# A change to a kernel

A Trainium2 kernel in Tile. Each change is traced through the code before it is run; then its result is given, and at the end why.

## The inputs

From the reference program:

~~~python
kernel_name = 'mk_adj_resnorm_d4_adj_512_0ef04c'
~~~

The reference program's inputs, by name, type and shape:

~~~text
x: float32 [128, 64, 512]
adj: float32 [128, 64, 64]
nodemask: bool [128, 64]
L0_gnn_W1: float32 [1024, 512]
L0_gnn_b1: float32 [1024]
L0_gnn_gamma: float32 [1024]
L0_gnn_beta: float32 [1024]
L0_gnn_W2: float32 [512, 1024]
L0_gnn_b2: float32 [512]
L1_gnn_w: float32 [512, 512]
L1_gnn_a: float32 [512]
L2_gnn_W1: float32 [512, 512]
L2_gnn_b1: float32 [512]
L2_gnn_W2: float32 [512, 512]
L2_gnn_b2: float32 [512]
L2_gnn_W3: float32 [512, 512]
L2_gnn_b3: float32 [512]
L3_gnn_W_qkv: float32 [512, 1536]
L3_gnn_W_out: float32 [512, 512]
L3_gnn_b_out: float32 [512]
~~~

## The kernel

This version passes the check below. Parts that the changes do not touch are left out, as marked.

~~~python
from contextlib import ExitStack, nullcontext
import concourse.bass as bass
import concourse.tile as tile
from concourse import mybir
from concourse.masks import make_identity
from concourse._compat import with_exitstack
FP = mybir.dt.float32
U8 = mybir.dt.uint8
AF = mybir.ActivationFunctionType
ALU = mybir.AluOpType
AX = mybir.AxisListType
P = 128
C = 64
D = 512
DH = 1024
HEADS = 8
G = 4
T = G * P
KD = D // P
Q = 256
EPS = 1e-5
BIG = 3.4028234663852886e38
LA = LD = LG = 0.33
B11, B21, B22, T1, T2, T3, T4 = range(7)
ORDER = (B11, T1, T2, B21, T3, B22, T4)
RING = 20
@with_exitstack
def kernel_body(
    ctx: ExitStack,
    tc: tile.TileContext,
    x: bass.AP,
    adj: bass.AP,
    adjT: bass.AP,
    mask_j: bass.AP,
    mask_i: bass.AP,
    mask_grp: bass.AP,
    mask_col: bass.AP,
# ... lines 38 to 55 left out
):
    nc = tc.nc
    NT = x.shape[0]
    NPAIR = NT // P
    NGRP = NPAIR // G
    SCALE = 64 ** -0.5
    const = ctx.enter_context(tc.tile_pool(name="const", bufs=1))
    wring = ctx.enter_context(tc.tile_pool(name="wring", bufs=RING))
    xp = ctx.enter_context(tc.tile_pool(name="xp", bufs=3))
    big = ctx.enter_context(tc.tile_pool(name="big", bufs=8))
    sp = ctx.enter_context(tc.tile_pool(name="sp", bufs=3))
    work = ctx.enter_context(tc.tile_pool(name="work", bufs=7))
    grp = ctx.enter_context(tc.tile_pool(name="grp", bufs=2))
    small = ctx.enter_context(tc.tile_pool(name="small", bufs=4))
    dram = ctx.enter_context(tc.tile_pool(name="dram", bufs=1, space=bass.MemoryType.DRAM))
    ps_acc = ctx.enter_context(tc.tile_pool(name="ps_acc", bufs=4, space=bass.MemoryType.PSUM))
    ps_gt = ctx.enter_context(tc.tile_pool(name="ps_gt", bufs=4, space=bass.MemoryType.PSUM))
    ident = const.tile([P, P], FP, name="ident")
    make_identity(nc, ident)
    identc = const.tile([P, C], FP, name="identc")
    nc.vector.tensor_add(identc, ident[:, 0:C], ident[:, C:P])
    bones = const.tile([P, 2, C], FP, name="bones")
    nc.vector.memset(bones, 0.0)
    nc.vector.memset(bones[0:C, 0, :], 1.0)
    nc.vector.memset(bones[C:P, 1, :], 1.0)
    ones = const.tile([P, P], FP, name="ones")
    nc.vector.memset(ones, 1.0)
    eps_t = const.tile([P, 1], FP, name="eps_t")
    nc.vector.memset(eps_t, EPS)
    def in_turn(*engines):
        stack = ExitStack()
        for e in engines:
            stack.enter_context(tc.issue_after(
                next(i for i in reversed(nc.cur_bb.bb.instructions) if i.engine == e)
            ))
        return stack
    PE, DVE, ACT, POOL, SP = (
        getattr(mybir.EngineType, n) for n in ("PE", "DVE", "Activation", "Pool", "SP")
    )
    def load_group(q):
        g0 = q * 2 * G
        xg = xp.tile([P, G, D], FP, name=f"x_{q}", tag="x")
        xsrc = x[q * T : (q + 1) * T, :].rearrange("(p t) d -> t p d", t=P)
        if q == 0:
            nc.scalar.dma_start(out=xg[:, 0:2], in_=xsrc[:, 0:2])
        atc = grp.tile([P, G, C], FP, name=f"atc_{q}", tag="atc", bufs=3)
        nc.sync.dma_start(out=atc, in_=adjT[g0 : g0 + 2 * G].rearrange("(p g) e i -> (g e) p i", g=2))
        if q == 0:
            nc.sync.dma_start(out=xg[:, 2:4], in_=xsrc[:, 2:4])
        adn = grp.tile([P, G, C], FP, name=f"adn_{q}", tag="adn", bufs=2)
        nc.sync.dma_start(out=adn, in_=adj[g0 : g0 + 2 * G].rearrange("(p g) i e -> (g i) p e", g=2))
        g = dict(q=q, atc=atc, adn=adn, x=xg)
        if q > 0:
            wb = grp.tile([P, G, C], FP, name=f"wb_{q}", tag="wb", bufs=1)
            for h in range(2):
                nc.sync.dma_start(
                    out=wb[h * C : (h + 1) * C],
                    in_=adj[g0 : g0 + 2 * G, 0, :].rearrange("(p g) e -> g p e", g=2)[h].partition_broadcast(C),
                )
            nc.sync.dma_start(out=xg, in_=xsrc)
            g["wb"] = wb
            load_atx(g)
            load_masks(g)
        return g
    def load_atx(g):
        g0 = g["q"] * 2 * G
        atx = grp.tile([P, 2, C], FP, name=f"atx_{g['q']}", tag="atx", bufs=3)
        for h in range(2):
            nc.sync.dma_start(
                out=atx[h * C : (h + 1) * C],
                in_=adjT[g0 : g0 + 2 * G].rearrange("(a z) e i -> z e a i", z=4)[1 + h],
            )
        g["atx"] = atx
    def load_masks(g):
        q = g["q"]
        mj = grp.tile([P, 2, 2, C], U8, name=f"mj_{q}", tag="mj", bufs=3)
        for p in range(2):
            nc.sync.dma_start(
                out=mj[p * C : (p + 1) * C].rearrange("p a g j -> p (a g j)"),
                in_=mask_j[p, q * 2 * P : (q + 1) * 2 * P].partition_broadcast(C),
            )
        mr = grp.tile([P, G, C], U8, name=f"mr_{q}", tag="mr", bufs=3)
        for h in range(2):
            nc.sync.dma_start(
                out=mr[h * C : (h + 1) * C].rearrange("p a i -> p (a i)"),
                in_=mask_grp[h, q * G * C : (q + 1) * G * C].partition_broadcast(C),
            )
        g["mj"], g["mr"] = mj, mr
    first = load_group(0)
    def load_row(src, n, name):
        t = const.tile([P, n], FP, name=name)
        nc.gpsimd.dma_start(out=t, in_=src.partition_broadcast(P))
        return t
    def load_col(src, n, name):
        t = const.tile([P, n], FP, name=name)
        nc.gpsimd.dma_start(out=t, in_=src.rearrange("(c p) -> p c", p=P))
        return t
    b1_bc = load_row(b1, DH, "b1_bc")
    ga_col = load_col(gamma, DH // P, "ga_col")
    be_col = load_col(beta, DH // P, "be_col")
    b2_bc = load_row(b2, D, "b2_bc")
    gb1_col = load_col(gb1, KD, "gb1_col")
    gb2_col = load_col(gb2, KD, "gb2_col")
    gb3_bc = load_row(gb3, D, "gb3_bc")
    bo_bc = load_row(bout, D, "bo_bc")
    wa_bc = const.tile([P, D], FP, name="wa_bc")
    bw_bc = const.tile([P, D], FP, name="bw_bc")
    mcol8 = const.tile([P, NPAIR], U8, name="mcol8")
    nc.gpsimd.dma_start(out=mcol8, in_=mask_col)
    mcol = const.tile([P, NPAIR], FP, name="mcol")
    nc.vector.tensor_copy(mcol, mcol8)
    mi8 = const.tile([P, NPAIR], U8, name="mi8")
    nc.gpsimd.dma_start(out=mi8, in_=mask_i)
    mi = const.tile([P, NPAIR], FP, name="mi")
    nc.vector.tensor_copy(mi, mi8)
    class Weight:
        def __init__(self, src, col0, name, halves=1, scaled=False):
            self.src, self.col0, self.name, self.halves, self.scaled = src, col0, name, halves, scaled
            self.kept = []
        def quad_src(self, u, k, n):
            r0, c0 = (u * 2 + k) * 2 * P, self.col0 + n * Q
            return self.src[r0 : r0 + 2 * P, c0 : c0 + Q].rearrange("(c p) n -> p c n", p=P)
        def tile(self, what, q, u):
            return wring.tile([P, 2, Q], FP, name=f"{self.name}{what}_{q}_{u}", tag="wq")
        def load(self, q, what, u):
            t = self.tile(f"w{what}", q, u)
            if what < 3 and not self.scaled:
                k, n = ((0, 0), (1, 0), (1, 1))[what]
                nc.sync.dma_start(out=t, in_=self.quad_src(u, k, n))
            else:
                nc.sync.dma_start(out=t, in_=self.kept[u][what])
            return t
        def load_quads(self):
            quads = []
            for u in range(self.halves):
                b = {}
                for k, n in ((0, 0), (0, 1), (1, 1), (1, 0)):
                    b[k, n] = self.tile(f"b{k}{n}", 0, u)
                    nc.sync.dma_start(out=b[k, n], in_=self.quad_src(u, k, n))
                quads.append(b)
            return quads
        def make(self, quads, engine):
            got = [[None] * self.halves for _ in range(7)]
            to_keep = []
            for u, b in enumerate(quads):
                t1, t2, t3, t4 = (self.tile(f"t{n}", 0, u) for n in range(1, 5))
# ... lines 202 to 208 left out
                for what, t in (whole | made if self.scaled else made).items():
                    kept[what] = dram.tile([P, 2, Q], FP, name=f"{self.name}k{what}_{u}", tag=f"{self.name}k{what}_{u}")
# ... lines 211 to 218 left out
        def load_raw(self):
            self.raw = []
            for u in range(self.halves):
                t = big.tile([P, 4, 2, Q], FP, name=f"{self.name}r_{u}", tag="big")
                for n, (k, m) in enumerate(((0, 0), (0, 1), (1, 1), (1, 0))):
                    nc.sync.dma_start(out=t[:, n], in_=self.quad_src(u, k, m))
                self.raw.append(t)
        def scale(self):
            quads = []
            for u, raw in enumerate(self.raw):
                s = big.tile([P, 4, 2, Q], FP, name=f"{self.name}s_{u}", tag="big")
                b = {}
                for n, (k, m) in enumerate(((0, 0), (0, 1), (1, 1), (1, 0))):
                    for c in range(2):
                        f = (u * 2 + k) * 2 + c
                        nc.scalar.mul(s[:, n, c], raw[:, n, c], ga_col[:, f : f + 1])
                    b[k, m] = s[:, n]
                quads.append(b)
            return quads
        def beta_times(self):
            bb = sp.tile([P, DH // P, P], FP, name="bb", tag="s")
            nc.gpsimd.tensor_copy(bb, be_col.unsqueeze(2).to_broadcast([P, DH // P, P]))
            ps = ps_gt.tile([P, 2, Q], FP, name="bwps", tag="gt")
            for n in range(2):
                for c in range(DH // P):
                    u, k, kc = c // 4, c // 2 % 2, c % 2
                    nc.tensor.matmul(
                        ps[:, n, :], bb[:, c, :], self.raw[u][:, ((0, 1), (3, 2))[k][n], kc, :],
                        start=(c == 0 and n == 0), stop=(c == DH // P - 1), skip_group_check=True,
                    )
            nc.scalar.copy(bw_bc, ps.rearrange("p n f -> p (n f)"))
    w_1 = [Weight(W1T, n * D, f"w1{'ab'[n]}") for n in range(2)]
    w_2 = Weight(W2T, 0, "w2", halves=2, scaled=True)
    w_g = [Weight(t, 0, f"gw{'abc'[n]}") for n, t in enumerate((gW1, gW2, gW3))]
    w_q, w_k, w_v = (Weight(Wqkv, n * D, f"w{'qkv'[n]}") for n in range(3))
    w_o = Weight(Wout, 0, "wo")
    w_l1 = Weight(w, 0, "w")
    class Stream:
        def __init__(self, uses):
            self.todo = []
            for wt, q in uses:
                if q == 0:
                    self.todo.append((wt, q, None, 8 * wt.halves))
                else:
                    self.todo += [(wt, q, what, wt.halves) for what in ORDER]
            self.here = {}
            self.held = 0
        def pump(self):
            while self.todo and self.held + self.todo[0][3] <= RING:
                wt, q, what, n = self.todo.pop(0)
                self.held += n
                if q > 0:
                    self.here[wt, q, what] = [wt.load(q, what, u) for u in range(wt.halves)]
                elif wt is w_1[0]:
                    quads = wt.load_quads()
                    with in_turn(DVE):
                        self.here[wt, q] = wt.make(quads, nc.vector)
                else:
                    self.here[wt, q] = wt.make(wt.scale() if wt.scaled else wt.load_quads(), nc.gpsimd)
        def take(self, wt, q, what):
            self.pump()
            if q > 0:
                return self.here.pop((wt, q, what))
            return self.here[wt, q][what]
        def done(self, wt, q, what):
            if q > 0:
                self.held -= wt.halves
            elif what == ORDER[-1]:
                self.held -= 8 * wt.halves
            self.pump()
    def load_wa():
        a_bc = work.tile([P, D], FP, name="a_bc", tag="w")
        nc.gpsimd.dma_start(out=a_bc, in_=a.partition_broadcast(P))
        wr = []
        for c in range(KD):
            t = work.tile([P, D], FP, name=f"wr_{c}", tag="w")
            nc.sync.dma_start(out=t, in_=w[c * P : (c + 1) * P, :])
            wr.append(t)
        return a_bc, wr
    def make_wa(a_bc, wr):
        wa_col = small.tile([P, KD], FP, name="wa_col", tag="wa_col", bufs=1)
        for c in range(KD):
            nc.vector.scalar_tensor_tensor(
                wr[c], wr[c], 1.0, a_bc, ALU.mult, ALU.mult, accum_out=wa_col[:, c : c + 1]
            )
        dg = work.tile([P, KD, P], FP, name="wa_diag", tag="w")
        for c in range(KD):
            nc.vector.tensor_scalar_mul(dg[:, c, :], ident, wa_col[:, c : c + 1])
        return dg
    def spread_wa(dg):
        ps = ps_gt.tile([P, D], FP, name="wa_ps", tag="gt")
        nc.tensor.matmul(ps, ones, dg.rearrange("p c d -> p (c d)"), start=True, stop=True)
        nc.scalar.copy(wa_bc, ps)
    def bcast(t, n):
        return t.unsqueeze(2).to_broadcast([P, n, C])
    def row2(t, c0):
        return t[:, c0 : c0 + Q].unsqueeze(1).to_broadcast([P, 2, Q])
    def rstd(mv, n, key):
        rs = small.tile([P, n], FP, name=f"rs_{key}", tag="rs")
        nc.scalar.activation(rs, mv[:, :, 1], AF.Sqrt, bias=eps_t)
        nc.vector.reciprocal(rs, rs)
        return rs
    def layer_norm(xg, key):
        mv = small.tile([P, G, 2], FP, name=f"mv_{key}", tag="mv")
        for p in range(G):
            st = small.tile([P, 6], FP, name=f"st_{key}_{p}", tag="st")
            nc.vector.bn_stats(st, xg[:, p, :])
            nc.vector.bn_aggr(mv[:, p, :], st)
        rs = rstd(mv, G, key)
        for p in range(G):
            nc.vector.tensor_scalar(
                xg[:, p, :], xg[:, p, :], mv[:, p, 0:1], rs[:, p : p + 1], ALU.subtract, ALU.mult
            )
    def graph_T(src, mat, dst, duo, key):
        ps = [ps_gt.tile([P, 4, 2, C], FP, name=f"gt_{key}_{duo}_{g}", tag="gt") for g in range(2)]
        for c in range(4):
            for p in range(2):
                for f in range(2):
                    for g in range(2):
                        rows, c0 = slice(g * C, (g + 1) * C), c * P + f * C
                        nc.tensor.matmul(
                            ps[g][f * C : (f + 1) * C, c, p, :],
                            src(2 * duo + p)[rows, c0 : c0 + C],
                            mat[rows, 2 * duo + p, :],
                            start=True, stop=True,
                        )
        o = dst[:, :, duo * Q : (duo + 1) * Q].rearrange("p c (a g i) -> p c a g i", a=2, g=2)
        for g in range(2):
            nc.scalar.copy(o[:, :, :, g, :], ps[g])
    last_add = {}
    def behind(key):
        return tc.issue_after(last_add[key]) if key in last_add else nullcontext()
    class Left:
        def __init__(self, key):
            self.key = key
            self.t = big.tile([P, KD, T], FP, name=f"aT_{key}", tag="big")
        def quad(self, m, k):
            return self.t[:, 2 * k : 2 * k + 2, m * Q : (m + 1) * Q]
        def sums(self):
            s = sp.tile([P, 3, 2, Q], FP, name=f"s_{self.key}", tag="s")
            s1, s2, s4 = (s[:, n] for n in range(3))
            s3 = self.quad(1, 0)
            nc.vector.tensor_add(s1, s3, self.quad(1, 1))
            nc.vector.tensor_sub(s2, s1, self.quad(0, 0))
            nc.vector.tensor_sub(s3, self.quad(0, 0), s3)
            nc.vector.tensor_sub(s4, self.quad(0, 1), s2)
            self.left = {
                B11: self.quad(0, 0), B21: self.quad(0, 1), B22: s4, T4: self.quad(1, 1),
                T1: s1, T2: s2, T3: s3,
            }
            return self
    def product(acc, lefts, wt_q, what, first, last, flipped):
        ws = stream.take(*wt_q, what)
        n_k = 2 * len(lefts)
# ... lines 373 to 385 left out
    def multiply(lefts, wt_q, dst, key, flipped=False, res=None, stops=(3,)):
        acc = [ps_acc.tile([P, 2, Q], FP, name=f"{n}_{key}", tag="acc") for n in "ab"]
        def snap(ps, m, n, what):
            t = work.tile([P, 2, Q], FP, name=f"{what}_{key}", tag="w")
            if res is None:
                nc.scalar.copy(t, ps)
            else:
                nc.vector.tensor_add(t, ps, res(m, n))
            return t
        pa, pc = acc
        product(pa, lefts, wt_q, B11, True, False, flipped)
        s1 = snap(pa, 0, 0, "u1")
        if 1 in stops:
            yield
        product(pc, lefts, wt_q, T1, True, False, flipped)
        s5 = snap(pc, 1, 1, "u5")
        product(pa, lefts, wt_q, T2, False, False, flipped)
        s2 = snap(pa, 0, 1, "u2")
        if 3 in stops:
            yield
        pb = ps_acc.tile([P, 2, Q], FP, name=f"c_{key}", tag="acc")
        product(pb, lefts, wt_q, B21, True, True, flipped)
        nc.vector.tensor_add(dst(0, 0), pb, s1)
        product(pa, lefts, wt_q, T3, False, False, flipped)
        nc.vector.tensor_add(dst(1, 1), pa, s5)
        if 5 in stops:
            yield
        product(pc, lefts, wt_q, B22, False, True, flipped)
        last_add[key] = nc.vector.tensor_add(dst(0, 1), pc, s2).ins
        product(pa, lefts, wt_q, T4, False, True, flipped)
        if res is None:
            nc.scalar.copy(dst(1, 0), pa)
        else:
            nc.vector.tensor_add(dst(1, 0), pa, res(1, 0))
    def whole(gen):
        for _ in gen:
            pass
    def nat(t):
        return lambda m, n: t[:, 2 * m : 2 * m + 2, n * Q : (n + 1) * Q]
    def turned(t):
        return lambda m, n: t[:, 2 * n : 2 * n + 2, m * Q : (m + 1) * Q]
    def prepare(g):
        q, atc, adn = g["q"], g["atc"], g["adn"]
        ht = grp.tile([P, G, C], FP, name=f"ht_{q}", tag="ht", bufs=1)
        nc.vector.tensor_scalar(ht, atc, 0.0, None, ALU.not_equal)
        db = small.tile([P, 2, G], FP, name=f"db_{q}", tag="db")
        nc.vector.reduce_sum(db[:, 1], ht, axis=AX.X)
        hn = grp.tile([P, 2, G, C], FP, name=f"hn_{q}", tag="hn", bufs=1)
        deg = small.tile([P, G], FP, name=f"deg_{q}", tag="deg")
        rowsum = small.tile([P, G], FP, name=f"rowsum_{q}", tag="rowsum")
        def by_rows():
            nc.vector.tensor_scalar(hn[:, 0], adn, 0.0, None, ALU.not_equal)
            nc.vector.reduce_sum(deg, hn[:, 0], axis=AX.X)
            nc.vector.reduce_sum(rowsum, adn, axis=AX.X)
        if q == 0:
            d_ps = [ps_gt.tile([P, G], FP, name=f"dps_{q}_{h}", tag="gt") for h in range(2)]
            for p in range(G):
                for h in range(2):
                    rows = slice(h * C, (h + 1) * C)
                    nc.tensor.matmul(
                        d_ps[h][rows, p : p + 1], ht[rows, p, :], atc[rows, p, 0:1], start=True, stop=True
                    )
            for h in range(2):
                rows = slice(h * C, (h + 1) * C)
                nc.vector.tensor_copy(db[rows, 0], d_ps[h][rows])
        else:
            by_rows()
            nc.vector.tensor_mul(hn[:, 1], hn[:, 0], g["wb"])
            nc.vector.reduce_sum(db[:, 0], hn[:, 1], axis=AX.X)
        gt0 = small.tile([P, 2, G], FP, name=f"gt0_{q}", tag="gt0")
        nc.vector.tensor_scalar(gt0, db, 0.0, None, ALU.is_gt)
        inv = small.tile([P, 2, G], FP, name=f"inv_{q}", tag="inv")
        nc.vector.tensor_mul(inv, db, gt0)
        nc.vector.tensor_sub(inv, inv, gt0)
        nc.vector.tensor_scalar_add(inv, inv, 1.0)
        nc.vector.reciprocal(inv, inv)
        nc.vector.tensor_mul(inv, inv, gt0)
        cs = small.tile([P, G], FP, name=f"cs_{q}", tag="cs")
        g["cs"], g["rowsum"] = cs, rowsum
        dg = grp.tile([P, G, C], FP, name=f"dg_{q}", tag="dg", bufs=1)
        nc.vector.tensor_mul(dg, identc.unsqueeze(1).to_broadcast([P, G, C]), bcast(inv[:, 0], G))
        hb = grp.tile([P, G, C], FP, name=f"hb_{q}", tag="hb", bufs=1)
        nc.vector.tensor_mul(hb, ht, bcast(inv[:, 1], G))
        yield
        rb_ps = ps_gt.tile([P, G, C], FP, name=f"rbps_{q}", tag="gt")
# ... lines 471 to 474 left out
        rb = grp.tile([P, G, C], FP, name=f"rb_{q}", tag="rb", bufs=1)
        nc.scalar.copy(rb, rb_ps)
        sm = grp.tile([P, G, C], FP, name=f"smat_{q}", tag="smat", bufs=2)
        s_ps = [ps_gt.tile([P, G, C], FP, name=f"sps_{q}_{h}", tag="gt") for h in range(2)]
# ... lines 479 to 491 left out
    def prepare_masks(g):
        q = g["q"]
        mj, mr = g["mj"], g["mr"]
        neg = grp.tile([P, 2, 2, C], FP, name=f"neg_{q}", tag="neg", bufs=1)
# ... lines 496 to 500 left out
        m2 = grp.tile([P, G, C], FP, name=f"m2_{q}", tag="m2", bufs=1)
        nc.vector.tensor_mul(m2, mr, bcast(mcol[:, q * G : (q + 1) * G], G))
        adt = grp.tile([P, G, C], FP, name=f"adt_{q}", tag="adt", bufs=1)
# ... lines 504 to 506 left out
        nc.vector.scalar_tensor_tensor(adt, g["atc"], LG / LA, adt, ALU.mult, ALU.add)
        nc.vector.tensor_mul(adt, adt, m2)
        g["neg"], g["adt"] = neg, adt
    def first_half(g):
        q, xg = g["q"], g["x"]
        pair = lambda p: xg[:, p, :]
        left = Left(f"l0_{q}")
        for duo in range(2):
            graph_T(pair, g["sm"], left.t, duo, f"l0_{q}")
        left.sums()
        yield "c1"
        h = [big.tile([P, 2, DH], FP, name=f"h_{q}_{m}", tag="big") for m in range(2)]
        for n in range(2):
            for i, _ in enumerate(multiply(
                [left], (w_1[n], q),
                lambda m, k: h[m][:, :, n * D + k * Q : n * D + (k + 1) * Q],
                f"l0w1{n}_{q}",
                res=lambda m, k: row2(b1_bc, n * D + k * Q),
                stops=(3, 5) if q == 1 and n == 0 else (3,),
            )):
                yield f"w1{'ab'[n]}{i + 1}"
            yield "w1" + "ab"[n]
            if n == 0:
                st = small.tile([P, G, 2, 6], FP, name=f"sth_{q}", tag="sth", bufs=2)
            with behind(f"l0w1{n}_{q}"):
                for m in range(2):
                    hn = h[m][:, :, n * D : (n + 1) * D]
                    nc.scalar.activation(hn, hn, AF.Relu)
                    for p in range(2):
                        nc.vector.bn_stats(st[:, 2 * m + p, n, :], hn[:, p, :])
            if n == 0:
                if q > 0:
                    with behind(f"l0w10_{q}"):
                        residual(g)
                yield "resid"
        for m in range(2):
            mv = small.tile([P, 2, 2], FP, name=f"mvh_{q}_{m}", tag="mvh")
            for p in range(2):
                nc.vector.bn_aggr(mv[:, p, :], st[:, 2 * m + p].rearrange("p c s -> p (c s)"))
            rs = rstd(mv, 2, f"h_{q}_{m}")
            for p in range(2):
                nc.vector.tensor_scalar(
                    h[m][:, p, :], h[m][:, p, :], mv[:, p, 0:1], rs[:, p : p + 1], ALU.subtract, ALU.mult
                )
        yield "lnh"
        lefts = [Left(f"l0h{u}_{q}") for u in range(2)]
        for duo in range(2):
            for u in range(2):
                graph_T(
                    lambda p: h[p // 2][:, p % 2, u * D : (u + 1) * D], g["sm"], lefts[u].t, duo, f"l0h{u}_{q}"
                )
            if duo == 0:
                yield "c2a"
        if q == 0:
            with in_turn(DVE):
                residual(g)
        for left in lefts:
            left.sums()
        yield "c2b"
        gen = multiply(lefts, (w_2, q), nat(xg), f"l0w2_{q}", res=nat(xg))
        next(gen)
        yield "w21"
        whole(gen)
        layer_norm(xg, f"l0_{q}")
        s4 = small.tile([P, G], FP, name=f"s4_{q}", tag="s4")
        for p in range(G):
            prod = work.tile([P, D], FP, name=f"xwa_{q}_{p}", tag="w")
            nc.vector.scalar_tensor_tensor(
                prod, xg[:, p, :], 1.0, wa_bc, ALU.mult, ALU.mult, accum_out=s4[:, p : p + 1]
            )
        e = grp.tile([P, G, C], FP, name=f"e_{q}", tag="e", bufs=1)
        nc.vector.tensor_mul(e, identc.unsqueeze(1).to_broadcast([P, G, C]), bcast(s4, G))
        yield "w2"
        ss = ps_gt.tile([P, G, C], FP, name=f"ss_{q}", tag="gt")
        nc.tensor.matmul(
            ss.rearrange("p a i -> p (a i)"), bones.rearrange("p g j -> p (g j)"),
            e.rearrange("p a i -> p (a i)"), start=True, stop=True,
        )
        t = grp.tile([P, G, C], FP, name=f"t_{q}", tag="t", bufs=1)
# ... lines 586 to 589 left out
        nc.vector.tensor_mul(t, t, g["atc"])
        yield "ss"
        den = ps_gt.tile([P, G, C], FP, name=f"den_{q}", tag="gt")
        nc.tensor.matmul(
            den.rearrange("p a i -> p (a i)"), bones.rearrange("p g j -> p (g j)"),
            t.rearrange("p a i -> p (a i)"), start=True, stop=True,
        )
        rd = grp.tile([P, G, C], FP, name=f"rd_{q}", tag="rd", bufs=1)
        nc.vector.reciprocal(rd, den)
        nc.vector.tensor_mul(t, t, rd)
        yield "den"
        left = Left(f"l1_{q}")
        for duo in range(2):
            graph_T(pair, t, left.t, duo, f"l1_{q}")
        left.sums()
        yield "c3"
        y = big.tile([P, G, D], FP, name=f"y_{q}", tag="big")
        for _ in multiply([left], (w_l1, q), nat(y), f"l1w_{q}"):
            yield "p1"
        for p in range(G):
            nc.vector.scalar_tensor_tensor(
                xg[:, p, :], y[:, p, :], g["rowsum"][:, p : p + 1], xg[:, p, :], ALU.mult, ALU.add
            )
        layer_norm(xg, f"l1_{q}")
        yield "p2"
    def residual(g):
        for p in range(G):
            nc.vector.scalar_tensor_tensor(
                g["x"][:, p, :], g["x"][:, p, :], 2.0, b2_bc, ALU.mult, ALU.add
            )
            nc.vector.scalar_tensor_tensor(
                g["x"][:, p, :], bw_bc, g["cs"][:, p : p + 1], g["x"][:, p, :], ALU.mult, ALU.add
            )
    def second_half(g):
        q, xg = g["q"], g["x"]
        pair = lambda p: xg[:, p, :]
        left = Left(f"l2_{q}")
# ... lines 627 to 631 left out
        for _ in multiply([left], (w_g[0], q), turned(h1.t), f"l2a_{q}", flipped=True):
# ... lines 633 to 637 left out
        g2 = big.tile([P, G, D], FP, name=f"g2_{q}", tag="big")
        for _ in multiply([h1], (w_g[1], q), nat(g2), f"l2b_{q}"):
# ... lines 640 to 647 left out
        for c2 in range(2):
            ps = [ps_gt.tile([P, 2, G, C], FP, name=f"gth2_{q}_{c2}_{h}", tag="gt") for h in range(2)]
# ... lines 650 to 668 left out
        g3 = big.tile([P, G, D], FP, name=f"g3_{q}", tag="big")
        for n, _ in enumerate(multiply([h2], (w_g[2], q), nat(g3), f"l2c_{q}", stops=(3, 5))):
            yield f"l2c{n + 1}"
        yield "l2c"
        for duo in range(2):
            ps = [ps_gt.tile([P, D], FP, name=f"agg_{q}_{duo}_{p}", tag="gt") for p in range(2)]
            for h in range(2):
                for p in range(2):
                    rows = slice(p * C, (p + 1) * C)
                    mat = g["atc"][rows, 2 * duo + p, :] if p == h else g["atx"][rows, duo, :]
                    nc.tensor.matmul(
                        ps[p][h * C : (h + 1) * C, :], mat, g3[rows, 2 * duo + h, :], start=True, stop=True
                    )
            for p in range(2):
                xr = xg[:, 2 * duo + p, :]
                nc.vector.tensor_add(xr, ps[p], xr)
        layer_norm(xg, f"l2_{q}")
        yield "agg"
        left = Left(f"xT_{q}")
        for duo in range(2):
            ps = [ps_gt.tile([P, KD, 2, C], FP, name=f"xtp_{q}_{duo}_{h}", tag="gt") for h in range(2)]
            for c in range(KD):
                for p in range(2):
                    for h in range(2):
                        rows = slice(h * C, (h + 1) * C)
                        nc.tensor.transpose(
                            ps[h][:, c, p, :], xg[rows, 2 * duo + p, c * P : (c + 1) * P], identc[rows]
                        )
            o = left.t[:, :, duo * Q : (duo + 1) * Q].rearrange("p c (a g i) -> p c a g i", a=2, g=2)
            for h in range(2):
                nc.scalar.copy(o[:, :, :, h, :], ps[h])
        left.sums()
        yield "xT"
        qT = big.tile([P, KD, T], FP, name=f"qT_{q}", tag="big")
        for _ in multiply([left], (w_q, q), turned(qT), f"q_{q}", flipped=True):
# ... lines 704 to 707 left out
        kT = big.tile([P, KD, T], FP, name=f"kT_{q}", tag="big")
        for _ in multiply([left], (w_k, q), turned(kT), f"k_{q}", flipped=True):
# ... lines 710 to 713 left out
        v = big.tile([P, G, D], FP, name=f"v_{q}", tag="big")
        for _ in multiply([left], (w_v, q), nat(v), f"v_{q}"):
# ... lines 716 to 725 left out
        yield "ptp"
        left = Left(f"oT_{q}")
        for duo in range(2):
            attend(g, duo, pts[duo], v, left)
        yield "pv"
        left.sums()
        yield "osum"
        for n, _ in enumerate(multiply([left], (w_o, q), nat(xg), f"wo_{q}", res=nat(xg), stops=(1, 3))):
            yield f"o{n + 1}"
        yield "o"
        with behind(f"q_{q + 1}"):
            layer_norm(xg, f"l3_{q}")
            nc.sync.dma_start(
                out=out[q * T : (q + 1) * T, :].rearrange("(p t) d -> t p d", t=P), in_=xg
            )
        yield "ln3"
    def scores(g, duo, qT, kT):
        q = g["q"]
        ps = [ps_gt.tile([P, 512], FP, name=f"dot_{q}_{duo}_{h2}", tag="gt") for h2 in range(2)]
        for hc in range(4):
            for gg in range(2):
                for p in range(2):
                    t0, c0 = (2 * duo + p) * P + gg * C, (2 * hc + gg) * C
                    for h2 in range(2):
                        rows = slice(h2 * C, (h2 + 1) * C)
                        nc.tensor.matmul(
                            ps[h2][p * C : (p + 1) * C, c0 : c0 + C],
                            qT[rows, hc, t0 : t0 + C],
                            kT[rows, hc, t0 : t0 + C],
                            start=True,
                            stop=True,
                        )
        ds = []
        for h2 in range(2):
            key = f"{q}_{duo}_{h2}"
            d = work.tile([P, 8, C], FP, name=f"sm_{key}", tag="w")
            nc.vector.scalar_tensor_tensor(
                d.rearrange("p (c g) j -> p c (g j)", g=2),
                ps[h2].rearrange("p (c t) -> p c t", c=4),
                SCALE,
                g["neg"][:, duo].rearrange("p g j -> p (g j)").unsqueeze(1).to_broadcast([P, 4, P]),
                ALU.mult,
                ALU.add,
            )
            ds.append(d)
        return ds
    def softmax(g, duo, ds, h2s):
        for h2 in h2s:
            d, key = ds[h2], f"{g['q']}_{duo}_{h2}"
            mx = small.tile([P, 8], FP, name=f"mx_{key}", tag="mx")
            nc.vector.reduce_max(mx, d, axis=AX.X)
            nc.vector.tensor_sub(d, d, bcast(mx, 8))
            nc.scalar.activation(d, d, AF.Exp)
            sm = small.tile([P, 8], FP, name=f"sum_{key}", tag="sum")
            nc.vector.reduce_sum(sm, d, axis=AX.X)
            nc.vector.reciprocal(sm, sm)
            nc.vector.tensor_mul(d, d, bcast(sm, 8))
    def turn_probs(g, duo, probs):
        q = g["q"]
        ps = [ps_gt.tile([P, HEADS, C], FP, name=f"ptp_{q}_{duo}_{p}", tag="gt") for p in range(2)]
# ... lines 786 to 794 left out
        for p in range(2):
            pt = work.tile([P, HEADS, C], FP, name=f"pt_{q}_{duo}_{p}", tag="w")
# ... lines 797 to 801 left out
    def attend(g, duo, pts, v, left):
        q = g["q"]
        ps = [ps_acc.tile([P, 4, 2, C], FP, name=f"pv_{q}_{duo}_{gg}", tag="acc") for gg in range(2)]
        for hc in range(4):
            for p in range(2):
                for h2 in range(2):
                    hd = 2 * hc + h2
                    for gg in range(2):
                        rows = slice(gg * C, (gg + 1) * C)
                        nc.tensor.matmul(
                            ps[gg][h2 * C : (h2 + 1) * C, hc, p, :],
                            v[rows, 2 * duo + p, hd * C : (hd + 1) * C],
                            pts[p][rows, h2 * 4 + hc, :],
                            start=True,
                            stop=True,
                        )
        o4 = left.t[:, :, duo * Q : (duo + 1) * Q].rearrange("p c (a g i) -> p c a g i", a=2, g=2)
        for gg in range(2):
            nc.scalar.mul(o4[:, :, :, gg, :], ps[gg], LA)
    start = """
        a0.c1 a0.w1a1 a0.w1a rows0 a0.resid a0.w1b1 wa a0.w1b a0.lnh bw a0.c2a a0.c2b rows1 a0.w21 prep1 a1.c1 a0.w2
        a1.w1a1 a1.w1a2 a0.ss a1.w1a a1.resid a0.den a0.c3 a0.p1 a0.p2 a1.w1b1 a1.w1b a1.lnh
    """.split()
    order = """
        t.v1 a.c1 t.v b.gt t.soft a.w1a1 a.w1a t.soft2 a.resid b.l2a1 b.l2a a.w1b1 t.ptp a.w1b t.pv a.lnh t.osum
        b.l2b1 a.c2a b.l2b a.c2b b.gb3 load a.w21 b.gh a.w2 rows b.l2c1 b.l2c2 a.ss b.l2c t.o1 a.den t.o2 a.c3 b.agg t.o
        a.p1 b.xT a.p2 b.q1 b.q t.ln3 b.k1 prep b.k b.dots
    """.split()
    lag = {"a": 0, "b": 1, "t": 2}
    todo = []
    for what in start:
        who, dot, name = what.partition(".")
        if dot:
            todo.append((who[0], int(who[1:]), name))
        elif what[-1].isdigit():
            todo.append((what[:-1], int(what[-1]), None))
        else:
            todo.append((what, 0, None))
    for step in range(1, NGRP + 2):
        for what in order:
            who, dot, name = what.partition(".")
            key = (who, step - lag[who], name) if dot else (what, step + 1, None)
            if 0 <= key[1] < NGRP and key not in todo:
                todo.append(key)
    used = {
        ("a", "w1a"): w_1[0], ("a", "w1b"): w_1[1], ("a", "w2"): w_2, ("a", "p2"): w_l1, ("b", "l2a"): w_g[0],
        ("b", "l2b"): w_g[1], ("b", "l2c"): w_g[2], ("b", "q"): w_q, ("b", "k"): w_k, ("t", "v"): w_v,
        ("t", "o"): w_o,
    }
    stream = Stream([(used[who, name], q) for who, q, name in todo if (who, name) in used])
    groups, gens, preps = {0: first}, {}, {0: prepare(first)}
    next(preps[0])
    next(preps[0])
    stream.pump()
    with in_turn(SP):
        w_2.load_raw()
        wa_parts = load_wa()
    with in_turn(SP):
        load_atx(first)
        load_masks(first)
        groups[1] = load_group(1)
    for n, (who, q, name) in enumerate(todo):
        with in_turn(PE) if n < len(start) else nullcontext():
            if who == "load":
                if q > 1:
                    groups[q] = load_group(q)
            elif who == "rows":
                if q > 0:
                    preps[q] = prepare(groups[q])
                with behind(f"l0w2_{q - 1}") if q > 1 else in_turn(DVE):
                    next(preps[q])
            elif who == "prep":
                next(preps[q])
            elif who == "wa":
                with in_turn(DVE):
                    wa_parts = make_wa(*wa_parts)
            elif who == "bw":
                w_2.beta_times()
                spread_wa(wa_parts)
            else:
                if ("a" if who == "a" else "b", q) not in gens:
                    gens["a" if who == "a" else "b", q] = (first_half if who == "a" else second_half)(groups[q])
                did = next(gens["a" if who == "a" else "b", q])
                assert did == name, (did, name)
def kernel(
    x, adj, nodemask, L0_gnn_W1, L0_gnn_b1, L0_gnn_gamma, L0_gnn_beta, L0_gnn_W2, L0_gnn_b2,
    L1_gnn_w, L1_gnn_a, L2_gnn_W1, L2_gnn_b1, L2_gnn_W2, L2_gnn_b2, L2_gnn_W3, L2_gnn_b3,
    L3_gnn_W_qkv, L3_gnn_W_out, L3_gnn_b_out,
):
# ... lines 891 to 893 left out
    N, C_, D_ = np.shape(x)
# ... lines 895 to 900 left out
        adj=adj,
        adjT=np.asarray(adj).transpose(0, 2, 1),
        mask_j=duos.transpose(1, 0, 2, 3).reshape(2, n_pair * C),
        mask_i=duos.transpose(1, 3, 0, 2).reshape(P, n_pair),
        mask_grp=mask.reshape(n_pair, 2, C).transpose(1, 0, 2).reshape(2, n_pair * C),
        mask_col=mask.reshape(n_pair, P).T,
# ... lines 907 to 911 left out
        b2=L0_gnn_b2,
# ... lines 913 to 915 left out
        gb1=L2_gnn_b1,
        gW2=L2_gnn_W2,
        gb2=L2_gnn_b2,
        gW3=L2_gnn_W3,
        gb3=L2_gnn_b3,
        Wqkv=wqkv.reshape(D, 3 * D),
        Wout=L3_gnn_W_out,
        bout=L3_gnn_b_out,
# ... lines 924 to 926 left out
    for name, v in ins.items():
        v = np.ascontiguousarray(v)
        arrays[f"in_{name}_dram"] = v
        args[name] = nc.dram_tensor(
            f"in_{name}_dram", v.shape, mybir.dt.from_np(v.dtype), kind="ExternalInput"
        ).ap()
    args["out"] = nc.dram_tensor("out_0_dram", (N * C, D), FP, kind="ExternalOutput").ap()
# ... lines 934 to 938 left out
~~~

## The check

Each version is built for the chip and then run in the instruction-level simulator with its race detector on. The run must end, and the outputs must be finite and agree with the reference within bounds. A version can fail by a data race, a semaphore race, a deadlock, NaN or inf, wrong values, a read of memory that it has not written, or a refusal by the build. The simulator fills memory that was never written with NaN and refuses most reads of bytes that still belong to an earlier tile. Tile gives a tile its slot at its first write; tiles of one tag take their slots in the order in which the code first writes them, while other ready work may be reordered; a deadlock over slots is found when the kernel is built.

## Change 1, to the kernel above

~~~diff
--- before.py
+++ after.py
@@ -20,6 +20,7 @@
 Q = 256
 EPS = 1e-5
 BIG = 3.4028234663852886e38
+TINY = 1.1754943508222875e-38
 LA = LD = LG = 0.33
 B11, B21, B22, T1, T2, T3, T4 = range(7)
 ORDER = (B11, T1, T2, B21, T3, B22, T4)
@@ -72,8 +73,6 @@
     ps_gt = ctx.enter_context(tc.tile_pool(name="ps_gt", bufs=4, space=bass.MemoryType.PSUM))
     ident = const.tile([P, P], FP, name="ident")
     make_identity(nc, ident)
-    identc = const.tile([P, C], FP, name="identc")
-    nc.vector.tensor_add(identc, ident[:, 0:C], ident[:, C:P])
     bones = const.tile([P, 2, C], FP, name="bones")
     nc.vector.memset(bones, 0.0)
     nc.vector.memset(bones[0:C, 0, :], 1.0)
@@ -82,6 +81,8 @@
     nc.vector.memset(ones, 1.0)
     eps_t = const.tile([P, 1], FP, name="eps_t")
     nc.vector.memset(eps_t, EPS)
+    identc = const.tile([P, C], FP, name="identc")
+    nc.vector.tensor_add(identc, ident[:, 0:C], ident[:, C:P])
     def in_turn(*engines):
         stack = ExitStack()
         for e in engines:
@@ -96,16 +97,14 @@
         g0 = q * 2 * G
         xg = xp.tile([P, G, D], FP, name=f"x_{q}", tag="x")
         xsrc = x[q * T : (q + 1) * T, :].rearrange("(p t) d -> t p d", t=P)
-        if q == 0:
-            nc.scalar.dma_start(out=xg[:, 0:2], in_=xsrc[:, 0:2])
         atc = grp.tile([P, G, C], FP, name=f"atc_{q}", tag="atc", bufs=3)
         nc.sync.dma_start(out=atc, in_=adjT[g0 : g0 + 2 * G].rearrange("(p g) e i -> (g e) p i", g=2))
+        g = dict(q=q, atc=atc, x=xg)
         if q == 0:
-            nc.sync.dma_start(out=xg[:, 2:4], in_=xsrc[:, 2:4])
-        adn = grp.tile([P, G, C], FP, name=f"adn_{q}", tag="adn", bufs=2)
-        nc.sync.dma_start(out=adn, in_=adj[g0 : g0 + 2 * G].rearrange("(p g) i e -> (g i) p e", g=2))
-        g = dict(q=q, atc=atc, adn=adn, x=xg)
-        if q > 0:
+            for m in range(2):
+                nc.sync.dma_start(out=xg[:, 2 * m : 2 * m + 2], in_=xsrc[:, 2 * m : 2 * m + 2])
+        else:
+            load_adn(g)
             wb = grp.tile([P, G, C], FP, name=f"wb_{q}", tag="wb", bufs=1)
             for h in range(2):
                 nc.sync.dma_start(
@@ -117,6 +116,10 @@
             load_atx(g)
             load_masks(g)
         return g
+    def load_adn(g):
+        g0 = g["q"] * 2 * G
+        g["adn"] = grp.tile([P, G, C], FP, name=f"adn_{g['q']}", tag="adn", bufs=2)
+        nc.sync.dma_start(out=g["adn"], in_=adj[g0 : g0 + 2 * G].rearrange("(p g) i e -> (g i) p e", g=2))
     def load_atx(g):
         g0 = g["q"] * 2 * G
         atx = grp.tile([P, 2, C], FP, name=f"atx_{g['q']}", tag="atx", bufs=3)
@@ -153,21 +156,15 @@
     b1_bc = load_row(b1, DH, "b1_bc")
     ga_col = load_col(gamma, DH // P, "ga_col")
     be_col = load_col(beta, DH // P, "be_col")
-    b2_bc = load_row(b2, D, "b2_bc")
-    gb1_col = load_col(gb1, KD, "gb1_col")
-    gb2_col = load_col(gb2, KD, "gb2_col")
-    gb3_bc = load_row(gb3, D, "gb3_bc")
-    bo_bc = load_row(bout, D, "bo_bc")
     wa_bc = const.tile([P, D], FP, name="wa_bc")
     bw_bc = const.tile([P, D], FP, name="bw_bc")
+    mcol = const.tile([P, NPAIR], FP, name="mcol")
+    mi = const.tile([P, NPAIR], FP, name="mi")
     mcol8 = const.tile([P, NPAIR], U8, name="mcol8")
-    nc.gpsimd.dma_start(out=mcol8, in_=mask_col)
-    mcol = const.tile([P, NPAIR], FP, name="mcol")
-    nc.vector.tensor_copy(mcol, mcol8)
     mi8 = const.tile([P, NPAIR], U8, name="mi8")
-    nc.gpsimd.dma_start(out=mi8, in_=mask_i)
-    mi = const.tile([P, NPAIR], FP, name="mi")
-    nc.vector.tensor_copy(mi, mi8)
+    def load_masks_cols():
+        nc.gpsimd.dma_start(out=mcol8, in_=mask_col)
+        nc.gpsimd.dma_start(out=mi8, in_=mask_i)
     class Weight:
         def __init__(self, src, col0, name, halves=1, scaled=False):
             self.src, self.col0, self.name, self.halves, self.scaled = src, col0, name, halves, scaled
@@ -246,7 +243,10 @@
                         ps[:, n, :], bb[:, c, :], self.raw[u][:, ((0, 1), (3, 2))[k][n], kc, :],
                         start=(c == 0 and n == 0), stop=(c == DH // P - 1), skip_group_check=True,
                     )
+                    if kc == 1 and k == 1 and not (n == 1 and u == 1):
+                        yield
             nc.scalar.copy(bw_bc, ps.rearrange("p n f -> p (n f)"))
+            yield
     w_1 = [Weight(W1T, n * D, f"w1{'ab'[n]}") for n in range(2)]
     w_2 = Weight(W2T, 0, "w2", halves=2, scaled=True)
     w_g = [Weight(t, 0, f"gw{'abc'[n]}") for n, t in enumerate((gW1, gW2, gW3))]
@@ -313,19 +313,19 @@
         return t.unsqueeze(2).to_broadcast([P, n, C])
     def row2(t, c0):
         return t[:, c0 : c0 + Q].unsqueeze(1).to_broadcast([P, 2, Q])
-    def rstd(mv, n, key):
+    def rstd(mv, n, key, at=slice(None)):
         rs = small.tile([P, n], FP, name=f"rs_{key}", tag="rs")
-        nc.scalar.activation(rs, mv[:, :, 1], AF.Sqrt, bias=eps_t)
-        nc.vector.reciprocal(rs, rs)
+        nc.scalar.activation(rs[:, at], mv[:, at, 1], AF.Sqrt, bias=eps_t)
+        nc.vector.reciprocal(rs[:, at], rs[:, at])
         return rs
-    def layer_norm(xg, key):
+    def layer_norm(xg, key, pairs=range(G)):
         mv = small.tile([P, G, 2], FP, name=f"mv_{key}", tag="mv")
-        for p in range(G):
+        for p in pairs:
             st = small.tile([P, 6], FP, name=f"st_{key}_{p}", tag="st")
             nc.vector.bn_stats(st, xg[:, p, :])
             nc.vector.bn_aggr(mv[:, p, :], st)
-        rs = rstd(mv, G, key)
-        for p in range(G):
+        rs = rstd(mv, G, key, slice(pairs[0], pairs[-1] + 1))
+        for p in pairs:
             nc.vector.tensor_scalar(
                 xg[:, p, :], xg[:, p, :], mv[:, p, 0:1], rs[:, p : p + 1], ALU.subtract, ALU.mult
             )
@@ -425,7 +425,7 @@
     def turned(t):
         return lambda m, n: t[:, 2 * n : 2 * n + 2, m * Q : (m + 1) * Q]
     def prepare(g):
-        q, atc, adn = g["q"], g["atc"], g["adn"]
+        q, atc = g["q"], g["atc"]
         ht = grp.tile([P, G, C], FP, name=f"ht_{q}", tag="ht", bufs=1)
         nc.vector.tensor_scalar(ht, atc, 0.0, None, ALU.not_equal)
         db = small.tile([P, 2, G], FP, name=f"db_{q}", tag="db")
@@ -434,9 +434,14 @@
         deg = small.tile([P, G], FP, name=f"deg_{q}", tag="deg")
         rowsum = small.tile([P, G], FP, name=f"rowsum_{q}", tag="rowsum")
         def by_rows():
-            nc.vector.tensor_scalar(hn[:, 0], adn, 0.0, None, ALU.not_equal)
+            nc.vector.tensor_scalar(hn[:, 0], g["adn"], 0.0, None, ALU.not_equal)
             nc.vector.reduce_sum(deg, hn[:, 0], axis=AX.X)
-            nc.vector.reduce_sum(rowsum, adn, axis=AX.X)
+            nc.vector.reduce_sum(rowsum, g["adn"], axis=AX.X)
+        inv = small.tile([P, 2, G], FP, name=f"inv_{q}", tag="inv")
+        def inverse(dst, src):
+            nc.vector.tensor_scalar_max(dst, src, TINY)
+            nc.vector.reciprocal(dst, dst)
+            nc.vector.scalar_tensor_tensor(dst, src, 0.0, dst, ALU.is_gt, ALU.mult)
         if q == 0:
             d_ps = [ps_gt.tile([P, G], FP, name=f"dps_{q}_{h}", tag="gt") for h in range(2)]
             for p in range(G):
@@ -445,21 +450,15 @@
                     nc.tensor.matmul(
                         d_ps[h][rows, p : p + 1], ht[rows, p, :], atc[rows, p, 0:1], start=True, stop=True
                     )
+            inverse(inv[:, 1], db[:, 1])
             for h in range(2):
                 rows = slice(h * C, (h + 1) * C)
-                nc.vector.tensor_copy(db[rows, 0], d_ps[h][rows])
+                inverse(inv[rows, 0], d_ps[h][rows])
         else:
             by_rows()
             nc.vector.tensor_mul(hn[:, 1], hn[:, 0], g["wb"])
             nc.vector.reduce_sum(db[:, 0], hn[:, 1], axis=AX.X)
-        gt0 = small.tile([P, 2, G], FP, name=f"gt0_{q}", tag="gt0")
-        nc.vector.tensor_scalar(gt0, db, 0.0, None, ALU.is_gt)
-        inv = small.tile([P, 2, G], FP, name=f"inv_{q}", tag="inv")
-        nc.vector.tensor_mul(inv, db, gt0)
-        nc.vector.tensor_sub(inv, inv, gt0)
-        nc.vector.tensor_scalar_add(inv, inv, 1.0)
-        nc.vector.reciprocal(inv, inv)
-        nc.vector.tensor_mul(inv, inv, gt0)
+            inverse(inv, db)
         cs = small.tile([P, G], FP, name=f"cs_{q}", tag="cs")
         g["cs"], g["rowsum"] = cs, rowsum
         dg = grp.tile([P, G, C], FP, name=f"dg_{q}", tag="dg", bufs=1)
@@ -517,11 +516,12 @@
         yield "c1"
         h = [big.tile([P, 2, DH], FP, name=f"h_{q}_{m}", tag="big") for m in range(2)]
         for n in range(2):
+            late = q == 0 and n == 0 or q == 1
             for i, _ in enumerate(multiply(
                 [left], (w_1[n], q),
                 lambda m, k: h[m][:, :, n * D + k * Q : n * D + (k + 1) * Q],
                 f"l0w1{n}_{q}",
-                res=lambda m, k: row2(b1_bc, n * D + k * Q),
+                res=None if late else lambda m, k: row2(b1_bc, n * D + k * Q),
                 stops=(3, 5) if q == 1 and n == 0 else (3,),
             )):
                 yield f"w1{'ab'[n]}{i + 1}"
@@ -531,12 +531,16 @@
             with behind(f"l0w1{n}_{q}"):
                 for m in range(2):
                     hn = h[m][:, :, n * D : (n + 1) * D]
+                    if late:
+                        nc.gpsimd.tensor_add(
+                            hn, hn, b1_bc[:, n * D : (n + 1) * D].unsqueeze(1).to_broadcast([P, 2, D])
+                        )
                     nc.scalar.activation(hn, hn, AF.Relu)
                     for p in range(2):
                         nc.vector.bn_stats(st[:, 2 * m + p, n, :], hn[:, p, :])
             if n == 0:
                 if q > 0:
-                    with behind(f"l0w10_{q}"):
+                    with behind(f"l0w10_{q}") if q > 1 else in_turn(DVE):
                         residual(g)
                 yield "resid"
         for m in range(2):
@@ -555,6 +559,8 @@
                 graph_T(
                     lambda p: h[p // 2][:, p % 2, u * D : (u + 1) * D], g["sm"], lefts[u].t, duo, f"l0h{u}_{q}"
                 )
+                if q == 0 and u == 0:
+                    next(bw_parts)
             if duo == 0:
                 yield "c2a"
         if q == 0:
@@ -601,10 +607,11 @@
         left = Left(f"l1_{q}")
         for duo in range(2):
             graph_T(pair, t, left.t, duo, f"l1_{q}")
-        left.sums()
         yield "c3"
+        with behind(f"wo_{q - 2}"):
+            left.sums()
         y = big.tile([P, G, D], FP, name=f"y_{q}", tag="big")
-        for _ in multiply([left], (w_l1, q), nat(y), f"l1w_{q}"):
+        for _ in multiply([left], (w_l1, q), nat(y), f"l1w_{q}", stops=(5,)):
             yield "p1"
         for p in range(G):
             nc.vector.scalar_tensor_tensor(
@@ -682,8 +689,9 @@
             for p in range(2):
                 xr = xg[:, 2 * duo + p, :]
                 nc.vector.tensor_add(xr, ps[p], xr)
-        layer_norm(xg, f"l2_{q}")
         yield "agg"
+        with behind(f"wo_{q - 1}") if q < NGRP - 1 else nullcontext():
+            layer_norm(xg, f"l2_{q}")
         left = Left(f"xT_{q}")
         for duo in range(2):
             ps = [ps_gt.tile([P, KD, 2, C], FP, name=f"xtp_{q}_{duo}_{h}", tag="gt") for h in range(2)]
@@ -734,10 +742,11 @@
             yield f"o{n + 1}"
         yield "o"
         with behind(f"q_{q + 1}"):
-            layer_norm(xg, f"l3_{q}")
-            nc.sync.dma_start(
-                out=out[q * T : (q + 1) * T, :].rearrange("(p t) d -> t p d", t=P), in_=xg
-            )
+            o = out[q * T : (q + 1) * T, :].rearrange("(p t) d -> t p d", t=P)
+            for pairs in (range(G),) if q < NGRP - 1 else (range(2), range(2, G)):
+                layer_norm(xg, f"l3_{q}_{pairs[0]}", pairs)
+                at = slice(pairs[0], pairs[-1] + 1)
+                nc.sync.dma_start(out=o[:, at], in_=xg[:, at])
         yield "ln3"
     def scores(g, duo, qT, kT):
         q = g["q"]
@@ -819,8 +828,10 @@
         for gg in range(2):
             nc.scalar.mul(o4[:, :, :, gg, :], ps[gg], LA)
     start = """
-        a0.c1 a0.w1a1 a0.w1a rows0 a0.resid a0.w1b1 wa a0.w1b a0.lnh bw a0.c2a a0.c2b rows1 a0.w21 prep1 a1.c1 a0.w2
-        a1.w1a1 a1.w1a2 a0.ss a1.w1a a1.resid a0.den a0.c3 a0.p1 a0.p2 a1.w1b1 a1.w1b a1.lnh
+        a0.c1 a0.w1a1 a0.w1a rows0 a0.resid a0.w1b1 a0.w1b a0.lnh bw a0.c2a a0.c2b rows1 a0.w21 prep1 wa a1.c1 a0.w2
+        wps a1.w1a1 a1.w1a2 a0.ss a1.w1a a0.den a0.c3 a1.resid a0.p1 a0.p2 a1.w1b1 a1.w1b a1.lnh b0.gt b0.l2a1 b0.l2a
+        b0.l2b1 a1.c2a b0.l2b a1.c2b b0.gb3 load2 a1.w21 b0.gh a1.w2 rows2 b0.l2c1 b0.l2c2 b0.l2c a1.ss b0.agg
+        a1.den a1.c3 a1.p1 b0.xT a1.p2
     """.split()
     order = """
         t.v1 a.c1 t.v b.gt t.soft a.w1a1 a.w1a t.soft2 a.resid b.l2a1 b.l2a a.w1b1 t.ptp a.w1b t.pv a.lnh t.osum
@@ -850,18 +861,27 @@
     }
     stream = Stream([(used[who, name], q) for who, q, name in todo if (who, name) in used])
     groups, gens, preps = {0: first}, {}, {0: prepare(first)}
-    next(preps[0])
+    with in_turn(DVE):
+        next(preps[0])
     next(preps[0])
     stream.pump()
     with in_turn(SP):
+        load_adn(first)
         w_2.load_raw()
-        wa_parts = load_wa()
-    with in_turn(SP):
+    with in_turn(SP, POOL):
         load_atx(first)
         load_masks(first)
         groups[1] = load_group(1)
+        wa_parts = load_wa()
+        b2_bc = load_row(b2, D, "b2_bc")
+        load_masks_cols()
+        gb1_col = load_col(gb1, KD, "gb1_col")
+        gb2_col = load_col(gb2, KD, "gb2_col")
+        gb3_bc = load_row(gb3, D, "gb3_bc")
+        bo_bc = load_row(bout, D, "bo_bc")
+    bw_parts = w_2.beta_times()
     for n, (who, q, name) in enumerate(todo):
-        with in_turn(PE) if n < len(start) else nullcontext():
+        with in_turn(PE) if n < todo.index(("b", 0, "gt")) else nullcontext():
             if who == "load":
                 if q > 1:
                     groups[q] = load_group(q)
@@ -875,9 +895,13 @@
             elif who == "wa":
                 with in_turn(DVE):
                     wa_parts = make_wa(*wa_parts)
+                    nc.vector.tensor_copy(mcol, mcol8)
+                    nc.vector.tensor_copy(mi, mi8)
+            elif who == "wps":
+                spread_wa(wa_parts)
             elif who == "bw":
-                w_2.beta_times()
-                spread_wa(wa_parts)
+                next(bw_parts)
+                next(bw_parts)
             else:
                 if ("a" if who == "a" else "b", q) not in gens:
                     gens["a" if who == "a" else "b", q] = (first_half if who == "a" else second_half)(groups[q])
~~~

### Trace

1. The diff, in order.
 - TINY is a new constant. `identc` is built after `eps_t`.
 - `load_group`: x_0 arrives by two SP DMAs. `adn` moves to `load_adn` (tag adn, bufs=2).
 - The row and column constants `b2_bc`, `gb1_col`, `gb2_col`, `gb3_bc` and `bo_bc` load later. `mcol`/`mi` get their DMAs in `load_masks_cols` and their casts in step `wa`.
 - `beta_times` becomes a generator (tile bwps, tag gt).
 - `rstd`/`layer_norm` take a range of pairs.
 - `prepare` gets `inverse` and drops gt0.
 - `first_half`: late bias on GpSimd, `next(bw_parts)`, later `left.sums()`, stops=(5,).
 - `second_half`: layer norm after "agg", and the output in two pieces for the last group.
 - `start` is reordered and lengthened; `wps`, split out of `bw`, becomes a separate step.
 - The preamble: wa tiles (tag w) load after group 1, under `in_turn(SP, POOL)`.

2. identc and x_0. Is `identc` written before use? Its add is traced in the constants block, and its first reader is `dg` in `prepare`. x_0 is covered by m=0 (0:2) and m=1 (2:4), all four pairs. Both are covered.

3. adn. `by_rows` now reads `g["adn"]` when called. For q=1, `load_adn(g)` runs inside `load_group`, before `prepare`. For q=0 the two early `next(preps[0])` calls precede `load_adn(first)`. The q==0 branch printed does not call `by_rows()`; its call lies in left-out lines of `prepare`. A third `next` at `rows0` comes after the load, which fits, but the call itself cannot be seen.

4. `inverse(inv[rows, 0], d_ps[h][rows])`. Are operands legal? `tensor_scalar_max` reads one PSUM input, and the last op has one tensor input in PSUM (src) and one in SBUF (dst). The Trainium skill's PSUM page allows VectorE at most one PSUM tensor input, so this holds. Values: src=0 gives reciprocal(1.18e-38)=8.5e37, finite, times 0 is 0; src=3 gives 1/3. For h=0,1 the rows 0:64 and 64:128 cover all of `inv[:,0]`.

5. beta_times. When does it yield? kc==1 and k==1 holds at c=3 and c=7. Trips: n=0 c=3 yield, n=0 c=7 yield, n=1 c=3 yield, n=1 c=7 suppressed, then the copy and a yield: 4 yields. Consumers: `bw` calls next twice, and `first_half` with q=0, u=0 calls it at duo 0 and duo 1: 4. The copy into `bw_bc` therefore precedes `residual(g)` of c2b.
 bwps is [P,2,256] fp32, 2048 bytes, one bank. The only `start` is n=0, c=0, and graph_T tiles between sit in other banks, so its bits survive.
 Slots of gt (4): bwps 1, the u=0 pair 2, the u=1 pair 2. The fifth needs a u=0 tile freed by its ScalarE copy, which does not wait on bwps. No cycle.

6. Big tag (8). raw0, raw1, l0_0, h0, h1, s0, s1, then the l0h0 tile makes 8. l0h1 needs l0_0, last read by w1b's products, which come earlier. Closed. For sp (3): bb plus the two l0h sums, with l0_0's sums already released.

7. Late bias. With `res=None` the snaps are plain copies and the four quadrants carry no bias; GpSimd then adds `b1_bc` to hn (SBUF, [P,2,512]) before the Relu. Each half gets the bias once. Memory is legal for GpSimd.

8. Work tag (7). a_bc and wr_0..3 hold 5 slots until `wa`, leaving 2 for u1, u5, u2. Does u2 lock up? u2 can wait for u1, released by `tensor_add(dst(0, 0), pb, s1)`. That add needs B21 in pb, a separate acc tile that does not need u2. In w21, B21 is traced in a0.w2, behind a1.c1 on PE; a1.c1 needs x_1 and sm_1, neither of which takes tag w. Progress is possible.

9. Stages. Is every name consumed in generator order? a0: ... c3, p1, p2, with `stops=(5,)` giving one "p1". a1: c1, w1a1, w1a2, w1a, resid, w1b1, w1b, lnh, c2a, c2b, w21, w2, ss, den, c3, p1, p2. b0 runs gt through xT. The remaining b0.q1 onward come from step 1 of `order`. The weight sequence (w_2 q=1 before w_g[2], then w_l1) keeps the order of the streams. The `behind` keys that do not exist give nullcontext.

10. mcol and mi. Their casts are in `wa`, after prep1. `prepare_masks` reads mcol, but its caller is in left-out lines, so whether that read comes first is not decided.

11. wa_bc. Who writes it, and when? The only writer is `nc.scalar.copy(wa_bc, ps)` in `spread_wa`. Formerly that ran in step `bw`, ahead of a0.c2a. Now it runs in `wps`. The new start reads `a0.w21 prep1 wa a1.c1 a0.w2` and on the next line `wps a1.w1a1`.
 What does a0.w2 trace? The generator stands at `yield "w21"`. The next call runs `whole(gen)`, `layer_norm(xg, f"l0_{q}")`, and then for p=0..3:
 `nc.vector.scalar_tensor_tensor(prod, xg[:, p, :], 1.0, wa_bc, ALU.mult, ALU.mult, accum_out=s4[:, p : p + 1])`
 then e, and only then `yield "w2"`. The assertion `did == name` fixes this: the loop item named w2 is the one that runs these four reads.

12. Can the write still come ahead of the reads? Tile derives dependencies from traced order. At a0.w2 no instruction has written `wa_bc`: the allocation is a bare `const.tile`, with no memset. `spread_wa`, traced one item later, becomes a write after those reads, so at best it is held behind them. `in_turn(PE)` only adds edges for PE instructions and makes nothing earlier. All four 512-column reads for q=0 therefore take bytes that nothing wrote. Group 1's reads in a1.w2 come after wps and are sound.

13. Remaining places. For the last group, `layer_norm` on range(2) and then range(2,4) writes and reads `rs[:, at]` over the same columns, under different keys, and each output DMA covers its own pairs. b2_bc is loaded before the loop and before `residual`. These hold.

14. Weighing. The `wa_bc` read in a0.w2 ahead of its only writer in wps is certain on every schedule. The mcol question is only possible and cannot be seen. The forecast is a failure on the read of never-written `wa_bc`, stopped as an unwritten read; NaN in s4 would be the next form of the same fault.

Verdict before the run: it reads memory that it has not written, or goes out of bounds (chance of passing: 3 in 100).

### Result

The version read memory that it had not written, or went out of bounds.

~~~text
RuntimeError: Attempt to read data for sbuf tensor wa_bc_113 (id: 16) accessed memory that's uninitialized
~~~

## Trying a fix

Steps 11 and 12 found it: `wa_bc_113` in the message is `wa_bc`, read for s4 in `a0.w2`, before `wps` writes it. A repair must trace `spread_wa` between `wa`, which makes `dg`, and the reads of `wa_bc` in `a0.w2`; placing `wps` after `a1.c1` keeps the split steps.

~~~diff
--- before.py
+++ after.py
@@ -829,6 +829,6 @@
             nc.scalar.mul(o4[:, :, :, gg, :], ps[gg], LA)
     start = """
-        a0.c1 a0.w1a1 a0.w1a rows0 a0.resid a0.w1b1 a0.w1b a0.lnh bw a0.c2a a0.c2b rows1 a0.w21 prep1 wa a1.c1 a0.w2
-        wps a1.w1a1 a1.w1a2 a0.ss a1.w1a a0.den a0.c3 a1.resid a0.p1 a0.p2 a1.w1b1 a1.w1b a1.lnh b0.gt b0.l2a1 b0.l2a
+        a0.c1 a0.w1a1 a0.w1a rows0 a0.resid a0.w1b1 a0.w1b a0.lnh bw a0.c2a a0.c2b rows1 a0.w21 prep1 wa a1.c1 wps a0.w2
+        a1.w1a1 a1.w1a2 a0.ss a1.w1a a0.den a0.c3 a1.resid a0.p1 a0.p2 a1.w1b1 a1.w1b a1.lnh b0.gt b0.l2a1 b0.l2a
         b0.l2b1 a1.c2a b0.l2b a1.c2b b0.gb3 load2 a1.w21 b0.gh a1.w2 rows2 b0.l2c1 b0.l2c2 b0.l2c a1.ss b0.agg
         a1.den a1.c3 a1.p1 b0.xT a1.p2
~~~

The copy into `wa_bc` is now traced before its first reader, so the four products wait for it. The new risk is slots: `dg` must get a tag w slot before the PE work of `a0.w2`. The five slots of `a_bc` and `wr` come free in `make_wa`, which needs none of that work. The `mcol` read in left-out callers could still hide a second fault, but the likely caller runs after `wa`. Chance of passing: 84 in 100.

The patched version passed the check.

The run confirms the one move of `wps` and, with it, that the slots of tag w and the reads in left-out callers give no failure in the check; the patched version was not run on a chip. The patch cures the fault. The PE work of `a0.w2` now queues behind the matmul of `spread_wa`, which waits for `dg`. `wps` directly after `wa` would also precede the readers.

## Why change 1 failed

The rule comes from the check and from how Tile orders work: bytes must be written before they are read, and dependencies follow the traced order, so a writer traced after its readers can only be held behind them. Before the change, `bw` ran `spread_wa` ahead of `a0.c2a`, which protected the four reads in `a0.w2`.

A chip would be harmed too: by the code's order, group 0's `s4` would be formed from leftover SBUF bytes, and the attention scores of that group would follow. Not run.

The trace in hindsight. The forecast was right, and by the real cause. Steps 11 and 12 decided it, and both hold. The recounts hold as well: four yields of `beta_times` against two plus two calls, five gt tiles for four slots, eight big tiles, and two work slots left beside `a_bc` and the four `wr` tiles.

Steps 3 and 10 rested on left-out lines: the q=0 call of `by_rows()` and the first reader of `mcol`. The patched version keeps both arrangements and passed, so the check settles those doubts, as it does the slot questions of steps 5, 6 and 8.

To carry over. When a producer becomes its own item in a hand-written schedule of generators, find which item runs each reader, remembering that an item executes the code in front of the yield it is named after. Then check that the producer's item is traced earlier.
